# Splitting the last output tile of the experts phase into column halves, with its own semaphores for the final normalisation

A Trainium2 kernel in raw Bass, reviewed for correctness before it was run.

## The reference

~~~python
import numpy as np
import jax
import jax.numpy as jnp
def _softmax(x, axis=-1):
    return jax.nn.softmax(x, axis=axis)
def _gelu(x):
    return jax.nn.gelu(x, approximate=True)
def _silu(x):
    return jax.nn.silu(x)
def _sigmoid(x):
    return jax.nn.sigmoid(x)
def _layernorm(x, axis=-1, eps=1e-05):
    m = jnp.mean(x, axis=axis, keepdims=True)
    v = jnp.var(x, axis=axis, keepdims=True)
    return (x - m) / jnp.sqrt(v + eps)
def _scatter_add(tgt, idx, src, axis=0):
    return tgt.at[idx].add(src)
def _segment_sum(src, seg, n):
    return jax.ops.segment_sum(src, seg, n)
kernel_name = 'mk_seq_postln_d1_jaxref_r4_1d5d1b'
def setup_inputs(seed: int=0):
    np.random.seed(seed)
    _w = jnp.asarray
    def _L0_attn_setup():
        import jax, jax.numpy as jnp
        import numpy as np
        B, T, D = (1, 512, 512)
        H, DK, DV, M = (16, 64, 128, 64)
        KEY_DIM, VALUE_DIM = (H * DK, H * DV)
        EPS = 1e-05
        CLAMP_MIN, CLAMP_MAX = (-32.0, 32.0)
        XAVIER_GAIN = 2.0 ** (-2.5)
        def _chunk_abc(q, k, v, s):
            scale = q.shape[-1] ** (-0.5)
            z = jax.lax.cumlogsumexp(s, axis=2)
            g = jnp.exp(jnp.concatenate([z[:, :, :1], z[:, :, :-1]], axis=2) - z)
            p = jnp.exp(s - z)
            tfirst = lambda x: jnp.moveaxis(x, 2, 0)
            qT, kT, vT, pT, gT = map(tfirst, (q * scale, k, v, p, g))
            b, h = (q.shape[0], q.shape[1])
            hk0 = jnp.zeros((b, h, q.shape[-1], s.shape[-1]), q.dtype)
            def step_k(hk, x):
                q_t, k_t, p_t, g_t = x
                hk = hk * g_t[:, :, None, :] + k_t[..., None] * p_t[:, :, None, :]
                return (hk, jnp.einsum('bhk,bhkm->bhm', q_t, hk))
            _, okT = jax.lax.scan(step_k, hk0, (qT, kT, pT, gT))
            pvT = jax.nn.softmax(okT, axis=-1)
            hv0 = jnp.zeros((b, h, s.shape[-1], v.shape[-1]), q.dtype)
            def step_v(hv, x):
                pv_t, v_t, p_t, g_t = x
                hv = hv * g_t[..., None] + p_t[..., None] * v_t[:, :, None, :]
                return (hv, jnp.einsum('bhm,bhmv->bhv', pv_t, hv))
            _, ovT = jax.lax.scan(step_v, hv0, (pvT, vT, pT, gT))
            return jnp.moveaxis(ovT, 0, 2)
        key = jax.random.key(seed)
        ks = jax.random.split(key, 8)
        def w(k, fan_in, fan_out):
            std = XAVIER_GAIN * np.sqrt(2.0 / (fan_in + fan_out))
            return jax.random.normal(k, (fan_in, fan_out), jnp.float32) * std
        return {'hidden_states': jax.random.normal(ks[0], (B, T, D), jnp.float32), 'Wq': w(ks[1], D, KEY_DIM), 'Wk': w(ks[2], D, KEY_DIM), 'Wv': w(ks[3], D, VALUE_DIM), 'Wg': w(ks[4], D, VALUE_DIM), 'Ws': w(ks[5], D, H * M), 'Wo': w(ks[6], VALUE_DIM, D), 'g_norm_weight': jnp.ones((DV,), jnp.float32)}
    _L0_attn_in = _L0_attn_setup()
    def _L0_ffn_setup():
        import jax, jax.numpy as jnp
        import numpy as np
        B, S, D, K, R = (4, 512, 512, 8, 64)
        key = jax.random.key(seed)
        ks = jax.random.split(key, 7)
        x = jax.random.normal(ks[0], (B, S, D), dtype=jnp.float32)
        U = jax.random.normal(ks[1], (K, D, R), dtype=jnp.float32) * 0.02
        V = jax.random.normal(ks[2], (K, R, D), dtype=jnp.float32) * 0.02
        W1 = jax.random.normal(ks[3], (D, D), dtype=jnp.float32) * 0.02
        b1 = jnp.zeros((D,), dtype=jnp.float32)
        W2 = jax.random.normal(ks[4], (D, K), dtype=jnp.float32) * 0.02
        b2 = jnp.zeros((K,), dtype=jnp.float32)
        return {'x': x, 'U': U, 'V': V, 'W1': W1, 'b1': b1, 'W2': W2, 'b2': b2}
    _L0_ffn_in = _L0_ffn_setup()
    _d = {'L0_attn_hidden_states': _L0_attn_in['hidden_states'], 'L0_attn_Wq': _L0_attn_in['Wq'], 'L0_attn_Wk': _L0_attn_in['Wk'], 'L0_attn_Wv': _L0_attn_in['Wv'], 'L0_attn_Wg': _L0_attn_in['Wg'], 'L0_attn_Ws': _L0_attn_in['Ws'], 'L0_attn_Wo': _L0_attn_in['Wo'], 'L0_attn_g_norm_weight': _L0_attn_in['g_norm_weight'], 'L0_ffn_U': _L0_ffn_in['U'], 'L0_ffn_V': _L0_ffn_in['V'], 'L0_ffn_W1': _L0_ffn_in['W1'], 'L0_ffn_b1': _L0_ffn_in['b1'], 'L0_ffn_W2': _L0_ffn_in['W2'], 'L0_ffn_b2': _L0_ffn_in['b2']}
    _x0 = _d['L0_attn_hidden_states']
    _d['L0_attn_hidden_states'] = jax.random.normal(jax.random.fold_in(jax.random.key(seed), 1), (4, 512, 512), dtype=_x0.dtype)
    del _x0
    return _d
def reference(L0_attn_hidden_states, L0_attn_Wq, L0_attn_Wk, L0_attn_Wv, L0_attn_Wg, L0_attn_Ws, L0_attn_Wo, L0_attn_g_norm_weight, L0_ffn_U, L0_ffn_V, L0_ffn_W1, L0_ffn_b1, L0_ffn_W2, L0_ffn_b2):
    def _L0_attn_ref(hidden_states, Wq, Wk, Wv, Wg, Ws, Wo, g_norm_weight):
        import jax, jax.numpy as jnp
        import numpy as np
        B, T, D = (1, 512, 512)
        H, DK, DV, M = (16, 64, 128, 64)
        KEY_DIM, VALUE_DIM = (H * DK, H * DV)
        EPS = 1e-05
        CLAMP_MIN, CLAMP_MAX = (-32.0, 32.0)
        XAVIER_GAIN = 2.0 ** (-2.5)
        def _chunk_abc(q, k, v, s):
            scale = q.shape[-1] ** (-0.5)
            z = jax.lax.cumlogsumexp(s, axis=2)
            g = jnp.exp(jnp.concatenate([z[:, :, :1], z[:, :, :-1]], axis=2) - z)
            p = jnp.exp(s - z)
            tfirst = lambda x: jnp.moveaxis(x, 2, 0)
            qT, kT, vT, pT, gT = map(tfirst, (q * scale, k, v, p, g))
            b, h = (q.shape[0], q.shape[1])
            hk0 = jnp.zeros((b, h, q.shape[-1], s.shape[-1]), q.dtype)
            def step_k(hk, x):
                q_t, k_t, p_t, g_t = x
                hk = hk * g_t[:, :, None, :] + k_t[..., None] * p_t[:, :, None, :]
                return (hk, jnp.einsum('bhk,bhkm->bhm', q_t, hk))
            _, okT = jax.lax.scan(step_k, hk0, (qT, kT, pT, gT))
            pvT = jax.nn.softmax(okT, axis=-1)
            hv0 = jnp.zeros((b, h, s.shape[-1], v.shape[-1]), q.dtype)
            def step_v(hv, x):
                pv_t, v_t, p_t, g_t = x
                hv = hv * g_t[..., None] + p_t[..., None] * v_t[:, :, None, :]
                return (hv, jnp.einsum('bhm,bhmv->bhv', pv_t, hv))
            _, ovT = jax.lax.scan(step_v, hv0, (pvT, vT, pT, gT))
            return jnp.moveaxis(ovT, 0, 2)
        b, t, _ = hidden_states.shape
        to_heads = lambda x, d: jnp.transpose(x.reshape(b, t, H, d), (0, 2, 1, 3))
        q = to_heads(hidden_states @ Wq, DK)
        k = to_heads(hidden_states @ Wk, DK)
        v = to_heads(hidden_states @ Wv, DV)
        s = jnp.clip(to_heads(hidden_states @ Ws, M), CLAMP_MIN, CLAMP_MAX)
        o = jnp.transpose(_chunk_abc(q, k, v, s), (0, 2, 1, 3))
        g = (hidden_states @ Wg).reshape(b, t, H, DV)
        o = o * jax.lax.rsqrt(jnp.mean(jnp.square(o), axis=-1, keepdims=True) + EPS) * g_norm_weight
        o = o * (g * jax.nn.sigmoid(g))
        return o.reshape(b, t, VALUE_DIM) @ Wo
    def _L0_ffn_ref(x, U, V, W1, b1, W2, b2):
        import jax, jax.numpy as jnp
        import numpy as np
        B, S, D, K, R = (4, 512, 512, 8, 64)
        h = jax.nn.relu(jnp.einsum('bsd,de->bse', x, W1) + b1)
        alpha = jax.nn.softmax(jnp.einsum('bse,ek->bsk', h, W2) + b2, axis=-1)
        vx = jnp.einsum('krd,bsd->bskr', V, x)
        uvx = jnp.einsum('kdr,bskr->bskd', U, vx)
        out = jnp.einsum('bsk,bskd->bsd', alpha, uvx)
        return out
    x = L0_attn_hidden_states
    x = _layernorm(x + _L0_attn_ref(x, L0_attn_Wq, L0_attn_Wk, L0_attn_Wv, L0_attn_Wg, L0_attn_Ws, L0_attn_Wo, L0_attn_g_norm_weight), axis=-1)
    x = _layernorm(x + _L0_ffn_ref(x, L0_ffn_U, L0_ffn_V, L0_ffn_W1, L0_ffn_b1, L0_ffn_W2, L0_ffn_b2), axis=-1)
    return x
_drawn_inputs = setup_inputs
def setup_inputs(seed=0):
    import zlib
    import numpy as np
    out = dict(_drawn_inputs(seed))
    spreads = {'L0_attn_g_norm_weight': (1.0, 0.6), 'L0_ffn_b1': (0.0, 0.8), 'L0_ffn_b2': (0.0, 0.8)}
    factors = {'L0_attn_Wq': 8.0,
     'L0_attn_Wk': 8.0,
     'L0_attn_Wv': 4.831,
     'L0_attn_Wg': 4.809,
     'L0_attn_Ws': 8.0,
     'L0_attn_Wo': 4.804,
     'L0_ffn_W1': 8.0,
     'L0_ffn_W2': 8.0}
    for name, (base, spread) in spreads.items():
        noise = np.random.default_rng([zlib.crc32(name.encode()), seed]).standard_normal(out[name].shape)
        drawn = base * np.exp(spread * noise) if base else spread * noise
        out[name] = jnp.asarray(drawn.astype(out[name].dtype))
    for name, factor in factors.items():
        out[name] = (out[name] * factor).astype(out[name].dtype)
    return out
~~~

## The kernel before

This version passed the check below.

Parts that the change does not touch are left out, as marked.

~~~python
from contextlib import ExitStack
import concourse.bass as bass
from concourse import mybir
from concourse.alu_op_type import AluOpType as ALU
ACT = mybir.ActivationFunctionType
F32 = mybir.dt.float32
F32R = mybir.dt.float32r
AX_X = mybir.AxisListType.X
P = 128
BANK = 512
B, T, D = 4, 512, 512
H, DK, DV, M = 16, 64, 128, 64
R_KEEP, K_EXP, R_EXP = 128, 8, 64
CLAMP = 32.0
EPS = 1e-5
KT = D // P
PAIRS = H // 2
CH = T // P
CELLS = PAIRS * B
VW = 2 * DV
NT = B * CH
KR = K_EXP * R_EXP
# ... lines 23 to 33 left out
P_USES = ["vg0", "vg1", "wo0", "wo1", "wo2", "wo3", "vg2", "vg3", "s", "q", "k", "a0", "a1"]
AHEAD = ("s", "q", "k", "a0", "a1")
# ... lines 36 to 49 left out
class Carried:
    def __init__(self, nc, ctx):
        self.nc = nc
        def sb(name, shape, dt=F32):
            return ctx.enter_context(nc.sbuf_tensor(name, shape, dt))
        def sem(name):
            return ctx.enter_context(nc.semaphore(name))
# ... lines 57 to 69 left out
        with ExitStack() as early:
            def later(name, shape, dt=F32):
                return early.enter_context(nc.sbuf_tensor(name, shape, dt))
# ... lines 73 to 79 left out
        self.later_tiles = 11
    def tile(self, g, t):
        return self.acc[:, g * CH + t, :]
    def prep_part(self, n, which):
# ... lines 84 to 98 left out
    def prep_low(self, dve, n, bank_):
        dve.wait_ge(self.prep_hi, n + 1)
        self.nc.vector.tensor_tensor(self.prep_part(n, 1), bank_[:], self.prep_part(n, 0).bitcast(F32),
                                     ALU.subtract).then_inc(self.prep_lo, 1)
    def w1_high(self, act, kt):
        if kt == 0:
            act.wait_ge(self.w1_in, 16)
        self.nc.scalar.activation(self.w1[0][:, kt, :], self.w1_raw[:, kt, :], ACT.Copy).then_inc(self.w1_hi_done, 1)
    def w1_low(self, pool, kt):
        pool.wait_ge(self.w1_hi_done, kt + 1)
        self.nc.gpsimd.tensor_tensor(self.w1[1][:, kt, :], self.w1_raw[:, kt, :],
                                     self.w1[0][:, kt, :].bitcast(F32), ALU.subtract).then_inc(self.w1_lo_done, 1)
    def norm1_stats(self, dve, g):
        for t in range(CH):
            self.nc.vector.bn_stats(out=self.st1[:, t, :], in_=self.tile(g, t)).then_inc(self.stats1, 1)
            dve.wait_ge(self.stats1, g * CH + t + 1)
            self.nc.vector.bn_aggr(out=self.mv1[:, t, :], in_=self.st1[:, t, :]).then_inc(self.moments1, 1)
        dve.wait_ge(self.moments1, (g + 1) * CH)
        self.nc.vector.tensor_scalar(self.va1[:], self.mv1[:, :, 1], EPS, None, ALU.add).then_inc(self.var1, 1)
    def norm1_rstd(self, pool, g):
        pool.wait_ge(self.var1, g + 1)
        self.nc.gpsimd.tensor_tensor(self.rs1[:], self.va1[:], self.minus_half[:, 0:CH],
                                     ALU.pow).then_inc(self.rstd1, 1)
    def norm1_apply(self, dve, g):
        dve.wait_ge(self.rstd1, g + 1)
        for t in range(CH):
            self.nc.vector.tensor_scalar(self.tile(g, t), self.tile(g, t), self.mv1[:, t, 0:1], self.rs1[:, t:t + 1],
                                         ALU.subtract, ALU.mult).then_inc(self.x1_done, 1)
    def x_turn(self, pe, g, kt, bank_):
        pe.wait_ge(self.x1_done, (g + 1) * CH)
        for t in range(CH):
            last = self.nc.tensor.transpose(bank_[:, t * P:(t + 1) * P], self.tile(g, t)[:, kt * P:(kt + 1) * P],
# ... lines 131 to 135 left out
    def x_low(self, dve, g, kt, bank_):
        dve.wait_ge(self.x_hi, g * KT + kt + 1)
        self.nc.vector.tensor_tensor(self.x1t[1][:, kt, :], bank_[:], self.x1t[0][:, kt, :].bitcast(F32),
                                     ALU.subtract).then_inc(self.x_lo, 1)
def build(nc, x, Wq, Wk, Wv, Wg, Ws, Wo, g_norm, U, V, W1, b1, W2, b2, out):
    with ExitStack() as whole:
# ... lines 142 to 144 left out
def attention(nc, car, x, Wq, Wk, Wv, Wg, Ws, Wo, g_norm, U, V, W1, b1, b2):
    acc, ident, minus_half = car.acc, car.ident, car.minus_half
    ctx = ExitStack()
    with ctx:
        def sb(name, shape, dt=F32):
            return ctx.enter_context(nc.sbuf_tensor(name, shape, dt))
        def bank(name):
            return ctx.enter_context(nc.psum_tensor(name, [P, BANK], F32))
        def sem(name):
            return ctx.enter_context(nc.semaphore(name))
# ... lines 155 to 180 left out
        with ExitStack() as early:
            v_hi = early.enter_context(nc.sbuf_tensor("v_hi", [P, CH - 1, VW], F32R))
            v_lo = early.enter_context(nc.sbuf_tensor("v_lo", [P, CH - 1, VW], F32R))
            e_tok_hi = early.enter_context(nc.sbuf_tensor("e_tok_hi", [P, CH - 1, P], F32R))
            e_tok_lo = early.enter_context(nc.sbuf_tensor("e_tok_lo", [P, CH - 1, P], F32R))
# ... lines 186 to 199 left out
        PB = [bank("p0"), bank("p1")]
        TB = [bank("t0"), bank("t1")]
        SB = [bank("s0"), bank("s1")]
        OB = bank("o")
        XB = bank("xb")
        XTB = [SB[1], SB[0], OB, XB]
        E_BANK, K_BANK, RZ_BANK, Y_BANK, PZ_BANK = TB[0], SB[1], TB[0], (TB[1], TB[0]), TB[1]
        O_BANK = (OB, TB[1])
# ... lines 208 to 242 left out
        def tokens(c):
            return slice(c * P, (c + 1) * P)
        def load_piece(sp, J, name, i):
            slot = raw[:, i % 3, :]
            if name == "sqk":
                w = (Ws, Wq, Wk)[i]
                src = w.rearrange("(k p) n -> p k n", p=P)[:, :, bass.ds(J * P, P)]
                sp.dma_start(slot.rearrange("p (k n) -> p k n", k=KT), src).then_inc(raw_in[i % 3], 16)
            elif name == "vg":
                kt = i - 3
                for half, w in ((0, Wv), (1, Wg)):
                    src = w[kt * P:(kt + 1) * P, bass.ds(J * VW, VW)]
                    sp.dma_start(slot[:, half * VW:(half + 1) * VW], src).then_inc(raw_in[i % 3], 16)
            else:
                h = i - 7
                src = Wo[bass.ds(J * VW + h * DV, DV), :]
                sp.dma_start(slot, src).then_inc(raw_in[i % 3], 16)
        LANDED = {0: (0, 1), 3: (0, 3), 6: (0, 5), 1: (1, 1), 4: (1, 3), 7: (1, 4), 2: (2, 1), 5: (2, 3), 8: (2, 4)}
        PER_PAIR = (5, 4, 4)
# ... lines 262 to 273 left out
        PREP = [bank_v0, bank_v1, TB[0], XB, SB[1], SB[0], bank_v0, bank_v1]
# ... lines 275 to 278 left out
        @block.sync
        def _(sp):
            xv = x.rearrange("b (n p) d -> b p n d", p=P)
            for c in range(CH):
                sp.dma_start(acc[:, c, :], xv[0, :, c, :]).then_inc(x0_in[c], 16)
            for i in range(3):
                load_piece(sp, 0, name_of(i), i)
            sp.dma_start(gn[:, 0:1], g_norm.rearrange("(p a) -> p a", a=1)).then_inc(gn_in, 16)
            for b in range(1, B - 1):
                sp.dma_start(acc[:, b * CH:(b + 1) * CH, :], xv[b]).then_inc(x_in[b], 16)
            for i in range(3, 9):
                sp.wait_ge(w_lo_done, i - 2)
                load_piece(sp, 0, name_of(i), i)
                if i == 5:
                    sp.dma_start(acc[:, (B - 1) * CH:B * CH, :], xv[B - 1]).then_inc(x_in[B - 1], 16)
            for J in range(1, PAIRS):
                for i in range(9):
                    if i == 0:
                        sp.wait_ge(w_lo_done, J * 7)
                    elif i < 3:
                        sp.wait_ge(wo_lo_done, J * 2 + (i - 2))
                    else:
                        sp.wait_ge(w_lo_done, J * 7 + (i - 2))
                    load_piece(sp, J, name_of(i), i)
            sp.wait_ge(vg_proj, CH * (CELLS - B + 1))
            sp.dma_start(car.v_raw[:], V.rearrange("k r d -> (k r) d").rearrange("(a p) d -> p a d", p=P)).then_inc(car.v_in, 16)
            for kt in range(KT):
                sp.dma_start(car.u_raw[:, kt, :, :],
                             U.rearrange("k (a p) r -> a p k r", p=P)[kt]).then_inc(car.u_in, 16)
            sp.wait_ge(vg_proj, CH * (CELLS - B + 2))
            sp.dma_start(car.w1_raw[:], W1.rearrange("(a p) n -> p a n", p=P)).then_inc(car.w1_in, 16)
            for n in range(KT):
                sp.dma_start(car.b1_col[:, n:n + 1],
                             b1[n * P:(n + 1) * P].rearrange("(p a) -> p a", a=1)).then_inc(car.small_in, 16)
            sp.dma_start(car.b2_row[:], b2.partition_broadcast(P)).then_inc(car.small_in, 16)
        def split_low(pool, J, i):
            pool.wait_ge(w_hi_done, J * 7 + (i + 1))
            nc.gpsimd.tensor_tensor(part(i, 1), raw[:, i % 3, :], part(i, 0).bitcast(F32),
                                    ALU.subtract).then_inc(w_lo_done, 1)
        def cell_gpsimd(pool, cell, J=None, last=False):
            if J is not None:
                for i in range(3):
                    split_low(pool, J, i)
            if last:
                car.norm1_rstd(pool, 0)
            pool.wait_ge(e_tok_hi_done, cell.count(1, 1))
            nc.gpsimd.tensor_tensor(e_tok_lo[:].rearrange("p c (h m) -> p c h m", h=2), e_tok[:, 0:CH - 1, 1:3, :],
                                    e_tok_hi[:].rearrange("p c (h m) -> p c h m", h=2).bitcast(F32),
                                    ALU.subtract).then_inc(e_tok_lo_done, 1)
            for c in range(CH - 1):
                pool.wait_ge(v_hi_done, cell.count(CH - 1, c + 1))
                nc.gpsimd.tensor_tensor(v_lo[:, c, :], v_tok[:, c, :], v_hi[:, c, :].bitcast(F32),
                                        ALU.subtract).then_inc(v_lo_done, 1)
            if J is not None:
                for i in range(3, 7):
                    split_low(pool, J, i)
            pool.wait_ge(ovar_done, cell.count(1, 1))
            nc.gpsimd.tensor_tensor(orstd[:], ovar[:], minus_half[:], ALU.pow).then_inc(orstd_done, 1)
        @block.gpsimd
        def _(pool):
            pool.wait_ge(own_done, 2)
            nc.gpsimd.affine_select(out=ident[:], in_=ident[:], compare_op=ALU.not_equal, fill=1.0, base=0,
                                    pattern=[[-1, P]], channel_multiplier=1).then_inc(const_done, 1)
            nc.gpsimd.affine_select(out=causal[:], in_=causal[:], compare_op=ALU.is_ge, fill=0.0, base=0,
                                    pattern=[[1, P]], channel_multiplier=-1).then_inc(const_done, 1)
            nc.gpsimd.memset(minus_half[:], -0.5).then_inc(const_done, 1)
            for i in range(7):
                split_low(pool, 0, i)
            pool.wait_ge(const_done, 3)
            cell_gpsimd(pool, Cell(None, 0))
            for n in range(1, CELLS - 1):
# ... lines 350 to 491 left out
        def sums_vector(dve, m):
            dve.wait_ge(e_done, m.count(1, 1))
            e = e_t[:, m.b % 2, :]
            nc.vector.tensor_tensor_scan(rz_t[:], e, e, 0.0, ALU.add, ALU.bypass).then_inc(z_done, 1)
        def inverse_vector(dve, m):
            dve.wait_ge(z_done, m.count(1, 1))
            nc.vector.reciprocal(rz_t[:], rz_t[:]).then_inc(rz_done, 1)
        def scores_kept(dve, m, h):
            bk, _ = p_turn(m.shifted(-1), f"a{h}")
            dve.wait_ge(scores, m.count(2, h + 1))
            nc.vector.tensor_tensor(
                ws_t[:, :, h, :], PB[bk][:].rearrange("p (c t) -> p c t", c=CH),
                causal[:].rearrange("p (a t) -> p a t", a=1).broadcast_to([P, CH, P]),
                ALU.mult).then_inc(scores_masked, 1)
        def weights_kept(dve, cell, h):
            dve.wait_ge(weights, cell.count(2, h + 1))
            nc.vector.tensor_tensor(
                ww_t[:, :, h, :], SB[h][:].rearrange("p (c t) -> p c t", c=CH),
                causal[:].rearrange("p (a t) -> p a t", a=1).broadcast_to([P, CH, P]),
                ALU.mult).then_inc(weights_masked, 1)
        def gate_vector(dve, cell, c):
            bk, _ = p_turn(cell, f"vg{c}")
# ... lines 514 to 516 left out
            nc.vector.scalar_tensor_tensor(out=gate[:, c, :], in0=th[:, c % 2, :], scalar=1.0,
                                           in1=PB[bk][:, VW:2 * VW], op0=ALU.add,
                                           op1=ALU.mult).then_inc(gate_done, 1)
        def y_vector(dve, prev):
            dve.wait_ge(orstd_done, prev.count(1, 1))
            dve.wait_ge(gate_done, prev.count(CH, CH))
            for c in range(CH):
                for h in range(2):
                    g = c * 2 + h
                    nc.vector.scalar_tensor_tensor(
                        out=y[:, c, h, :], in0=O_BANK[h][:, c * DV:(c + 1) * DV],
                        scalar=orstd[:, g:g + 1], in1=gate[:, c, h * DV:(h + 1) * DV],
                        op0=ALU.mult, op1=ALU.mult).then_inc(y_done, 1)
        def y_low(dve, cell, half):
            prev = cell.shifted(-1)
            dve.wait_ge(yt_hi_done, prev.count(2, half + 1))
            nc.vector.tensor_tensor(yt_lo[:, half, :, :, :].rearrange("p c h t -> p (c h t)"), Y_BANK[half][:],
                                    yt_hi[:, half, :, :, :].rearrange("p c h t -> p (c h t)").bitcast(F32),
                                    ALU.subtract).then_inc(yt_lo_done, 1)
        def kept(dve, cell, c, summed, done, dst, src, rows_own):
            dve.wait_ge(summed, cell.count(CH - 1, c + 1))
            nc.vector.tensor_tensor(dst, src, rows_own, ALU.mult).then_inc(done, 1)
        def add_rows(dve, cell, c):
            prev = cell.shifted(-1)
            bk, _ = p_turn(cell, f"wo{c}")
            a = acc[:, prev.batch * CH + c, :]
            dve.wait_ge(rows, prev.count(CH, c + 1))
            nc.vector.tensor_tensor(a, PB[bk][:], a, ALU.add).then_inc(added, 1)
        def low_rows(dve, J):
            for i in (7, 8):
                dve.wait_ge(wo_hi_done, J * 2 + (i - 6))
                nc.vector.scalar_tensor_tensor(out=part(i, 1), in0=raw[:, i % 3, :], scalar=gn[:, 1:2],
                                               in1=part(i, 0).bitcast(F32), op0=ALU.mult,
                                               op1=ALU.subtract).then_inc(wo_lo_done, 1)
        def cell_vector(dve, cell, wo_J=None, last=False):
            nxt = cell.shifted(1)
# ... lines 553 to 568 left out
            nc.vector.tensor_tensor(flat, OB[:], rz_tok[:].rearrange("p c n -> p (c n)"),
                                    ALU.mult).then_inc(ok_scaled, 1)
            dve.wait_ge(ok_scaled, cell.count(1, 1))
            nc.vector.tensor_reduce(top[:], groups, AX_X, ALU.max).then_inc(top_done, 1)
# ... lines 573 to 575 left out
            nc.vector.tensor_tensor(groups, groups,
                                    top[:].rearrange("p (g a) -> p g a", a=1).broadcast_to([P, 2 * CH, M]),
                                    ALU.subtract).then_inc(ok_less_top, 1)
            if not first(cell):
                add_rows(dve, cell, 1)
            dve.wait_ge(exp_done, cell.count(1, 1))
            nc.vector.tensor_tensor(pz[:].rearrange("p c h m -> p (c h m)"), flat,
                                    rz_tok[:].rearrange("p c n -> p (c n)"), ALU.mult).then_inc(pz_done, 1)
            if not first(cell):
                add_rows(dve, cell, 2)
            nc.vector.tensor_reduce(esum[:], groups, AX_X, ALU.add).then_inc(esum_done, 1)
            dve.wait_ge(esum_done, cell.count(1, 1))
            nc.vector.scalar_tensor_tensor(out=esq[:], in0=esum[:], scalar=EPS, in1=esum[:], op0=ALU.mult,
                                           op1=ALU.mult).then_inc(esq_done, 1)
            if not first(cell):
                add_rows(dve, cell, 3)
# ... lines 592 to 622 left out
            nc.vector.scalar_tensor_tensor(out=ovar[:], in0=osq[:], scalar=1.0 / DV, in1=esq[:], op0=ALU.mult,
                                           op1=ALU.add).then_inc(ovar_done, 1)
        @block.vector
        def _(dve):
# ... lines 627 to 633 left out
            def x_low(b):
                for kt in range(KT):
                    g = b * KT + kt
                    dve.wait_ge(xt_hi_done, g + 1)
                    nc.vector.tensor_tensor(xt_lo[b][:, kt, :], XTB[g % 4][:], xt_hi[b][:, kt, :].bitcast(F32),
                                            ALU.subtract).then_inc(xt_lo_done, 1)
            m = Cell(None, 0)
            x_low(0)
# ... lines 642 to 673 left out
        def wait_read(pe, read, before):
            if before is not None:
                its_cell, use = before
                done, per_cell, k = read[use]
                pe.wait_ge(done, its_cell.count(per_cell, k))
        def split_product(out_, terms, done=None):
            n = len(terms)
            for k, ((lh, ll), (rh, rl)) in enumerate(terms):
                nc.tensor.matmul(out_, lh, rh, start=(k == 0), stop=False)
                nc.tensor.matmul(out_, lh, rl, start=False, stop=False)
                last = nc.tensor.matmul(out_, ll, rh, start=False, stop=(k == n - 1))
            return last if done is None else last.then_inc(done, 1)
        def feature_proj(pe, m, i, done, turning=False):
            bk, before = p_turn(m.shifted(-1), "sqk"[i])
# ... lines 688 to 835 left out
        def _(pe):
# ... lines 837 to 845 left out
            for b in range(1, B):
                pe.wait_ge(x_in[b], 16)
                for kt in range(KT):
# ... lines 849 to 851 left out
                    for c in range(CH):
                        mm = nc.tensor.transpose(XTB[g % 4][:, tokens(c)], acc[:, b * CH + c, kt * P:(kt + 1) * P], ident[:])
                    mm.then_inc(xt_turned, 1)
                if b < 3:
# ... lines 856 to 869 left out
            turned_y(pe, tail, 1)
            car.x_turn(pe, 0, 3, X1[3])
            pe.wait_ge(car.prep_lo, 2 * KT)
            for c in range(CH):
                output_rows(pe, tail, c)
def experts(nc, car, W2, out):
    G = B
    acc, ident, tile = car.acc, car.ident, car.tile
    (w1_hi, w1_lo), (vt_hi, vt_lo), (ut_hi, ut_lo), (x1t_hi, x1t_lo) = car.w1, car.vt, car.ut, car.x1t
    ctx = ExitStack()
    with ctx:
        def sb(name, shape, dt=F32):
            return ctx.enter_context(nc.sbuf_tensor(name, shape, dt))
        def sem(name):
            return ctx.enter_context(nc.semaphore(name))
        sb("carried", [P, car.later_tiles, KT * D])
        w2_pad = sb("w2_pad", [P, KT, P], F32R)
        ht = sb("ht", [P, KT, T])
        w = sb("w", [P, CH, K_EXP, R_EXP])
        wt_hi, wt_lo = sb("wt_hi", [P, CH, KT, P], F32R), sb("wt_lo", [P, CH, KT, P], F32R)
        alpha = sb("alpha", [P, CH, K_EXP])
        a_top, a_sum = sb("a_top", [P, CH]), sb("a_sum", [P, CH])
        st2, mv2 = sb("st2", [P, CH, 6]), sb("mv2", [P, CH, 2])
        va2, rs2 = sb("va2", [P, CH]), sb("rs2", [P, CH])
        w2_raw = sb("w2_raw", [P, KT, K_EXP])
        ht_hi, ht_lo = sb("ht_hi", [P, KT, T], F32R), sb("ht_lo", [P, KT, T], F32R)
        lt = sb("lt", [P, T])
        AB = [ctx.enter_context(nc.psum_tensor(f"a{i}", [P, BANK], F32)) for i in range(4)]
        LB = ctx.enter_context(nc.psum_tensor("l", [P, BANK], F32))
        XT = [ctx.enter_context(nc.psum_tensor(f"xt{i}", [P, BANK], F32)) for i in range(2)]
        WT = [ctx.enter_context(nc.psum_tensor("wt", [P, BANK], F32)), LB]
        w2_in, out_sent, zeroed = sem("w2_in"), sem("out_sent"), sem("zeroed")
        stats2, moments2, var2, rstd2, x2_done = sem("stats2"), sem("moments2"), sem("var2"), sem("rstd2"), sem("x2_done")
        h_proj, h_done, logits, vx = sem("h_proj"), sem("h_done"), sem("logits"), sem("vx")
        w2_hi_done, w2_lo_done = sem("w2_hi_done"), sem("w2_lo_done")
        h_hi_done, h_lo_done = sem("h_hi_done"), sem("h_lo_done")
        logits_t, lt_done, a_joined = sem("logits_t"), sem("lt_done"), sem("a_joined")
        a_biased, a_topped, a_less_top, a_exp = sem("a_biased"), sem("a_topped"), sem("a_less_top"), sem("a_exp")
        a_summed, a_inverse, alpha_done = sem("a_summed"), sem("a_inverse"), sem("alpha_done")
        w_done, w_turned, w_hi, w_lo = sem("w_done"), sem("w_turned"), sem("w_hi"), sem("w_lo")
        rows, added = sem("f_rows"), sem("f_added")
        NORM2 = ([slice(0, CH)], [slice(t, t + 1) for t in range(CH)])
        block = ctx.enter_context(nc.Block())
        @block.sync
        def _(sp):
            sp.wait_ge(zeroed, 1)
            sp.dma_start(w2_raw[:], W2.rearrange("(a p) n -> p a n", p=P)).then_inc(w2_in, 16)
            ov = out.rearrange("b (t p) d -> p b t d", p=P)
            for g in range(G):
                for t in range(CH):
                    sp.wait_ge(x2_done, g * CH + t + 1)
                    sp.dma_start(ov[:, g, t, :], acc[:, g * CH + t, :]).then_inc(out_sent, 16)
            sp.wait_ge(out_sent, 16 * G * CH)
        @block.gpsimd
        def _(pool):
            for g in range(1, G + 1):
                if g < G:
                    car.norm1_rstd(pool, g)
                for n in range(KT):
                    pool.wait_ge(h_hi_done, (g - 1) * KT + n + 1)
                    nc.gpsimd.tensor_tensor(ht_lo[:, n, :], ht[:, n, :], ht_hi[:, n, :].bitcast(F32),
                                            ALU.subtract).then_inc(h_lo_done, 1)
                for i, tiles in enumerate(NORM2[g == G]):
                    pool.wait_ge(var2, g + i)
                    nc.gpsimd.tensor_tensor(rs2[:, tiles], va2[:, tiles], car.minus_half[:, tiles],
                                            ALU.pow).then_inc(rstd2, 1)
        PE_TURNS = [("w", 0), ("w", 1), ("x", 0), ("x", 1), ("w", 2), ("x", 2), ("w", 3), ("x", 3)]
        @block.scalar
        def _(act):
            act.wait_ge(car.small_in, 16 * (KT + 1))
            def group(g, last):
                for n in range(KT):
                    act.wait_ge(h_proj, g * KT + n + 1)
                    nc.scalar.activation(ht[:, n, :], AB[n][:], ACT.Relu, bias=car.b1_col[:, n:n + 1]).then_inc(h_done, 1)
                    act.wait_ge(h_done, g * KT + n + 1)
                    nc.scalar.activation(ht_hi[:, n, :], ht[:, n, :], ACT.Copy).then_inc(h_hi_done, 1)
                if g == 0:
                    act.wait_ge(w2_in, 16)
                    nc.scalar.activation(w2_pad[:, :, 0:K_EXP], w2_raw[:], ACT.Copy).then_inc(w2_hi_done, 1)
                act.wait_ge(logits_t, g + 1)
                nc.scalar.activation(lt[:], LB[:], ACT.Copy).then_inc(lt_done, 1)
                act.wait_ge(a_less_top, g + 1)
                nc.scalar.activation(alpha[:], alpha[:], ACT.Exp).then_inc(a_exp, 1)
                for kind, k in PE_TURNS:
                    if kind == "w":
                        act.wait_ge(w_turned, g * CH + k + 1)
                        nc.scalar.activation(wt_hi[:, k, :, :].rearrange("p a t -> p (a t)"),
                                             WT[k % 2][:], ACT.Copy).then_inc(w_hi, 1)
                    elif not last:
                        car.x_high(act, g + 1, k, XT[k % 2])
            for g in range(G):
                group(g, g == G - 1)
        @block.vector
        def _(dve):
            nc.vector.memset(w2_pad[:].bitcast(F32), 0.0).then_inc(zeroed, 1)
            def add_tile(g, t):
                dve.wait_ge(rows, g * CH + t + 1)
                nc.vector.tensor_tensor(tile(g, t), AB[t][:], tile(g, t), ALU.add).then_inc(added, 1)
                dve.wait_ge(added, g * CH + t + 1)
                nc.vector.bn_stats(out=st2[:, t, :], in_=tile(g, t)).then_inc(stats2, 1)
                dve.wait_ge(stats2, g * CH + t + 1)
                nc.vector.bn_aggr(out=mv2[:, t, :], in_=st2[:, t, :]).then_inc(moments2, 1)
            def var_plus_eps(g, tiles):
                dve.wait_ge(moments2, g * CH + tiles.stop)
                nc.vector.tensor_scalar(va2[:, tiles], mv2[:, tiles, 1], EPS, None, ALU.add).then_inc(var2, 1)
            def norm2(g, i, tiles):
                dve.wait_ge(rstd2, g + i + 1)
                for t in range(tiles.start, tiles.stop):
                    nc.vector.tensor_scalar(tile(g, t), tile(g, t), mv2[:, t, 0:1], rs2[:, t:t + 1],
                                            ALU.subtract, ALU.mult).then_inc(x2_done, 1)
            def group(g, last):
                if not last:
                    car.norm1_stats(dve, g + 1)
                    car.norm1_apply(dve, g + 1)
                if g > 0:
                    norm2(g - 1, 0, NORM2[0][0])
                if g == 0:
                    dve.wait_ge(w2_hi_done, 1)
                    nc.vector.tensor_tensor(w2_pad[:, :, K_EXP:2 * K_EXP], w2_raw[:], w2_pad[:, :, 0:K_EXP].bitcast(F32),
                                            ALU.subtract).then_inc(w2_lo_done, 1)
                dve.wait_ge(logits, g + 1)
                by_token = WT[0][:].rearrange("p (t n) -> p t n", t=CH)
                nc.vector.tensor_tensor(alpha[:], by_token[:, :, 0:K_EXP],
                                        car.b2_row[:].rearrange("p (a k) -> p a k", a=1).broadcast_to([P, CH, K_EXP]),
                                        ALU.add).then_inc(a_joined, 1)
                dve.wait_ge(a_joined, g + 1)
                nc.vector.tensor_tensor(alpha[:], by_token[:, :, K_EXP:2 * K_EXP], alpha[:],
                                        ALU.add).then_inc(a_biased, 1)
                dve.wait_ge(a_biased, g + 1)
                nc.vector.tensor_reduce(a_top[:], alpha[:], AX_X, ALU.max).then_inc(a_topped, 1)
                dve.wait_ge(a_topped, g + 1)
                nc.vector.tensor_tensor(alpha[:], alpha[:],
                                        a_top[:].rearrange("p (t a) -> p t a", a=1).broadcast_to([P, CH, K_EXP]),
                                        ALU.subtract).then_inc(a_less_top, 1)
                dve.wait_ge(a_exp, g + 1)
                nc.vector.tensor_reduce(a_sum[:], alpha[:], AX_X, ALU.add).then_inc(a_summed, 1)
                dve.wait_ge(a_summed, g + 1)
                nc.vector.reciprocal(a_sum[:], a_sum[:]).then_inc(a_inverse, 1)
                dve.wait_ge(a_inverse, g + 1)
                nc.vector.tensor_tensor(alpha[:], alpha[:],
                                        a_sum[:].rearrange("p (t a) -> p t a", a=1).broadcast_to([P, CH, K_EXP]),
                                        ALU.mult).then_inc(alpha_done, 1)
                dve.wait_ge(alpha_done, g + 1)
                def weighted(t):
                    dve.wait_ge(vx, g * CH + t + 1)
                    nc.vector.tensor_tensor(
                        w[:, t, :, :], AB[t][:].rearrange("p (k r) -> p k r", k=K_EXP),
                        alpha[:, t, :].rearrange("p (k a) -> p k a", a=1).broadcast_to([P, K_EXP, R_EXP]),
                        ALU.mult).then_inc(w_done, 1)
                def w_low(k):
                    dve.wait_ge(w_hi, g * CH + k + 1)
                    nc.vector.tensor_tensor(wt_lo[:, k, :, :].rearrange("p a t -> p (a t)"), WT[k % 2][:],
                                            wt_hi[:, k, :, :].rearrange("p a t -> p (a t)").bitcast(F32),
                                            ALU.subtract).then_inc(w_lo, 1)
                for t in range(3):
                    weighted(t)
                w_low(0)
                w_low(1)
                weighted(3)
                if last:
                    w_low(2)
                    for t, tiles in enumerate(NORM2[1]):
                        add_tile(g, t)
                        var_plus_eps(g, tiles)
                        if t == 0:
                            w_low(3)
                        else:
                            norm2(g, t - 1, NORM2[1][t - 1])
                    norm2(g, CH - 1, NORM2[1][CH - 1])
                else:
                    for kind, k in PE_TURNS[2:]:
                        if kind == "w":
                            w_low(k)
                        else:
                            car.x_low(dve, g + 1, k, XT[k % 2])
                    for t in range(CH):
                        add_tile(g, t)
                    var_plus_eps(g, NORM2[0][0])
            for g in range(G):
                group(g, g == G - 1)
        @block.tensor
        def _(pe):
            def split_product(out_, terms, done):
                n = len(terms)
                for k, ((lh, ll), (rh, rl)) in enumerate(terms):
                    nc.tensor.matmul(out_, lh, rh, start=(k == 0), stop=False)
                    nc.tensor.matmul(out_, lh, rl, start=False, stop=False)
                    last = nc.tensor.matmul(out_, ll, rh, start=False, stop=(k == n - 1))
                last.then_inc(done, 1)
            def tokens(t):
                return slice(t * P, (t + 1) * P)
            def blocks(bank_, blks, done):
                for i, blk in enumerate(blks):
                    mm = nc.tensor.transpose(bank_[:, tokens(i)], blk, ident[:])
                mm.then_inc(done, 1)
            pe.wait_ge(car.w1_lo_done, KT)
            def group(g, last):
                pe.wait_ge(car.x_lo, (g + 1) * KT)
                for n in range(KT):
                    if g > 0:
                        pe.wait_ge(added, (g - 1) * CH + n + 1)
                    split_product(AB[n][:], [((w1_hi[:, kt, tokens(n)], w1_lo[:, kt, tokens(n)]),
                                              (x1t_hi[:, kt, :], x1t_lo[:, kt, :])) for kt in range(KT)], h_proj)
                def vx_tile(t):
                    pe.wait_ge(h_done, g * KT + t + 1)
                    split_product(AB[t][:], [((x1t_hi[:, kt, tokens(t)], x1t_lo[:, kt, tokens(t)]),
                                              (vt_hi[:, kt, :], vt_lo[:, kt, :])) for kt in range(KT)], vx)
                vx_tile(0)
# ... lines 1078 to 1084 left out
                def turn_one(i):
                    kind, k = PE_TURNS[i]
                    if kind == "w":
                        pe.wait_ge(w_done, g * CH + k + 1)
                        if g * CH + k >= 2:
                            pe.wait_ge(w_lo, g * CH + k - 1)
                        blocks(WT[k % 2], [w[:, k, 2 * n:2 * n + 2, :].rearrange("p k r -> p (k r)") for n in range(KT)],
                               w_turned)
                    elif not last:
                        if k >= 2:
                            pe.wait_ge(car.x_lo, (g + 1) * KT + k - 1)
                        car.x_turn(pe, g + 1, k, XT[k % 2])
                def out_tile(t):
                    pe.wait_ge(w_lo, g * CH + t + 1)
                    split_product(AB[t][:], [((wt_hi[:, t, n, :], wt_lo[:, t, n, :]),
                                              (ut_hi[:, n, :], ut_lo[:, n, :])) for n in range(KT)], rows)
                vx_tile(1)
                pe.wait_ge(lt_done, g + 1)
                blocks(WT[0], [lt[:, tokens(t)] for t in range(CH)], logits)
                vx_tile(2)
                turn_one(0)
                turn_one(1)
                vx_tile(3)
                turn_one(2)
                turn_one(3)
                out_tile(0)
                turn_one(4)
                turn_one(5)
                out_tile(1)
                turn_one(6)
                turn_one(7)
                out_tile(2)
                out_tile(3)
            for g in range(G):
                group(g, g == G - 1)
_INS = ["L0_attn_hidden_states", "L0_attn_Wq", "L0_attn_Wk", "L0_attn_Wv", "L0_attn_Wg", "L0_attn_Ws", "L0_attn_Wo",
        "L0_attn_g_norm_weight", "L0_ffn_U", "L0_ffn_V", "L0_ffn_W1", "L0_ffn_b1", "L0_ffn_W2", "L0_ffn_b2"]
_OUT = (B, T, D)
def kernel(**inputs):
    import numpy as _np
    import concourse.bacc as _bacc
    from concourse import mybir as _mybir
    from concourse.bass_utils import run_bass_kernel_spmd as _run
    nc = _bacc.Bacc("TRN2", target_bir_lowering=False, num_devices=1)
    arrays, args = {}, []
    for name in _INS:
        a = _np.ascontiguousarray(inputs[name])
        arrays[f"in_{name}"] = a
        args.append(nc.dram_tensor(f"in_{name}", a.shape, _mybir.dt.from_np(a.dtype), kind="ExternalInput").ap())
    args.append(nc.dram_tensor("out", _OUT, _mybir.dt.float32, kind="ExternalOutput").ap())
    build(nc, *args)
    r = _run(nc, [arrays], core_ids=[0])
    return r.results[0]["out"]
~~~

## The change

The change shortens the kernel's tail. The last token tile of the last batch is produced as two 256-column products, so the vector engine can add the residual and take `bn_stats` of the first half while the tensor engine computes the second. The two sets of statistics are joined by one `bn_aggr`, and the tile is normalised and stored half by half so that the first store starts early. The other tiles keep their path, and the last group's reciprocal deviations move to a semaphore of their own.

~~~diff
--- before.py
+++ after.py
@@ -890,8 +890,9 @@
         alpha = sb("alpha", [P, CH, K_EXP])
         a_top, a_sum = sb("a_top", [P, CH]), sb("a_sum", [P, CH])
         st2, mv2 = sb("st2", [P, CH, 6]), sb("mv2", [P, CH, 2])
         va2, rs2 = sb("va2", [P, CH]), sb("rs2", [P, CH])
+        st_last = sb("st_last", [P, 2, 6])
         w2_raw = sb("w2_raw", [P, KT, K_EXP])
         ht_hi, ht_lo = sb("ht_hi", [P, KT, T], F32R), sb("ht_lo", [P, KT, T], F32R)
         lt = sb("lt", [P, T])
         AB = [ctx.enter_context(nc.psum_tensor(f"a{i}", [P, BANK], F32)) for i in range(4)]
@@ -907,20 +908,25 @@
         a_biased, a_topped, a_less_top, a_exp = sem("a_biased"), sem("a_topped"), sem("a_less_top"), sem("a_exp")
         a_summed, a_inverse, alpha_done = sem("a_summed"), sem("a_inverse"), sem("alpha_done")
         w_done, w_turned, w_hi, w_lo = sem("w_done"), sem("w_turned"), sem("w_hi"), sem("w_lo")
         rows, added = sem("f_rows"), sem("f_added")
-        NORM2 = ([slice(0, CH)], [slice(t, t + 1) for t in range(CH)])
+        last_rows, last_added, last_stats, last_rstd = (
+            sem("last_rows"), sem("last_added"), sem("last_stats"), sem("last_rstd"))
+        HALVES = (slice(0, D // 2), slice(D // 2, D))
         block = ctx.enter_context(nc.Block())
         @block.sync
         def _(sp):
             sp.wait_ge(zeroed, 1)
             sp.dma_start(w2_raw[:], W2.rearrange("(a p) n -> p a n", p=P)).then_inc(w2_in, 16)
             ov = out.rearrange("b (t p) d -> p b t d", p=P)
             for g in range(G):
-                for t in range(CH):
+                for t in range(CH - (g == G - 1)):
                     sp.wait_ge(x2_done, g * CH + t + 1)
                     sp.dma_start(ov[:, g, t, :], acc[:, g * CH + t, :]).then_inc(out_sent, 16)
-            sp.wait_ge(out_sent, 16 * G * CH)
+            for i, cols in enumerate(HALVES):
+                sp.wait_ge(x2_done, G * CH + i)
+                sp.dma_start(ov[:, G - 1, CH - 1, cols], acc[:, G * CH - 1, cols]).then_inc(out_sent, 16)
+            sp.wait_ge(out_sent, 16 * (G * CH + 1))
         @block.gpsimd
         def _(pool):
             for g in range(1, G + 1):
                 if g < G:
@@ -928,12 +934,15 @@
                 for n in range(KT):
                     pool.wait_ge(h_hi_done, (g - 1) * KT + n + 1)
                     nc.gpsimd.tensor_tensor(ht_lo[:, n, :], ht[:, n, :], ht_hi[:, n, :].bitcast(F32),
                                             ALU.subtract).then_inc(h_lo_done, 1)
-                for i, tiles in enumerate(NORM2[g == G]):
-                    pool.wait_ge(var2, g + i)
-                    nc.gpsimd.tensor_tensor(rs2[:, tiles], va2[:, tiles], car.minus_half[:, tiles],
-                                            ALU.pow).then_inc(rstd2, 1)
+                if g < G:
+                    pool.wait_ge(var2, g)
+                    nc.gpsimd.tensor_tensor(rs2[:], va2[:], car.minus_half[:, 0:CH], ALU.pow).then_inc(rstd2, 1)
+            for t in range(CH):
+                pool.wait_ge(var2, G + t)
+                nc.gpsimd.tensor_tensor(rs2[:, t:t + 1], va2[:, t:t + 1], car.minus_half[:, t:t + 1],
+                                        ALU.pow).then_inc(last_rstd, 1)
         PE_TURNS = [("w", 0), ("w", 1), ("x", 0), ("x", 1), ("w", 2), ("x", 2), ("w", 3), ("x", 3)]
         @block.scalar
         def _(act):
             act.wait_ge(car.small_in, 16 * (KT + 1))
@@ -968,22 +977,35 @@
                 dve.wait_ge(added, g * CH + t + 1)
                 nc.vector.bn_stats(out=st2[:, t, :], in_=tile(g, t)).then_inc(stats2, 1)
                 dve.wait_ge(stats2, g * CH + t + 1)
                 nc.vector.bn_aggr(out=mv2[:, t, :], in_=st2[:, t, :]).then_inc(moments2, 1)
-            def var_plus_eps(g, tiles):
-                dve.wait_ge(moments2, g * CH + tiles.stop)
-                nc.vector.tensor_scalar(va2[:, tiles], mv2[:, tiles, 1], EPS, None, ALU.add).then_inc(var2, 1)
-            def norm2(g, i, tiles):
-                dve.wait_ge(rstd2, g + i + 1)
-                for t in range(tiles.start, tiles.stop):
-                    nc.vector.tensor_scalar(tile(g, t), tile(g, t), mv2[:, t, 0:1], rs2[:, t:t + 1],
-                                            ALU.subtract, ALU.mult).then_inc(x2_done, 1)
+            def var_plus_eps(g, first_tile=0, tiles=CH):
+                dve.wait_ge(moments2, g * CH + first_tile + tiles)
+                nc.vector.tensor_scalar(va2[:, first_tile:first_tile + tiles], mv2[:, first_tile:first_tile + tiles, 1],
+                                        EPS, None, ALU.add).then_inc(var2, 1)
+            def norm2(g, t, cols=slice(0, D)):
+                whole_tile = tile(g, t)
+                nc.vector.tensor_scalar(whole_tile[:, cols], whole_tile[:, cols], mv2[:, t, 0:1], rs2[:, t:t + 1],
+                                        ALU.subtract, ALU.mult).then_inc(x2_done, 1)
+            def norm2_last(t, cols):
+                dve.wait_ge(last_rstd, t + 1)
+                for c in cols:
+                    norm2(G - 1, t, c)
+            def add_half(i):
+                whole_tile = tile(G - 1, CH - 1)
+                dve.wait_ge(last_rows, i + 1)
+                nc.vector.tensor_tensor(whole_tile[:, HALVES[i]], AB[CH - 1][:, HALVES[i]], whole_tile[:, HALVES[i]],
+                                        ALU.add).then_inc(last_added, 1)
+                dve.wait_ge(last_added, i + 1)
+                nc.vector.bn_stats(out=st_last[:, i, :], in_=whole_tile[:, HALVES[i]]).then_inc(last_stats, 1)
             def group(g, last):
                 if not last:
                     car.norm1_stats(dve, g + 1)
                     car.norm1_apply(dve, g + 1)
                 if g > 0:
-                    norm2(g - 1, 0, NORM2[0][0])
+                    dve.wait_ge(rstd2, g)
+                    for t in range(CH):
+                        norm2(g - 1, t)
                 if g == 0:
                     dve.wait_ge(w2_hi_done, 1)
                     nc.vector.tensor_tensor(w2_pad[:, :, K_EXP:2 * K_EXP], w2_raw[:], w2_pad[:, :, 0:K_EXP].bitcast(F32),
                                             ALU.subtract).then_inc(w2_lo_done, 1)
@@ -1027,25 +1049,31 @@
                 w_low(1)
                 weighted(3)
                 if last:
                     w_low(2)
-                    for t, tiles in enumerate(NORM2[1]):
+                    for t in range(CH - 1):
                         add_tile(g, t)
-                        var_plus_eps(g, tiles)
+                        var_plus_eps(g, t, 1)
                         if t == 0:
                             w_low(3)
                         else:
-                            norm2(g, t - 1, NORM2[1][t - 1])
-                    norm2(g, CH - 1, NORM2[1][CH - 1])
+                            norm2_last(t - 1, [slice(0, D)])
+                    add_half(0)
+                    norm2_last(CH - 2, [slice(0, D)])
+                    add_half(1)
+                    dve.wait_ge(last_stats, 2)
+                    nc.vector.bn_aggr(out=mv2[:, CH - 1, :], in_=st_last[:]).then_inc(moments2, 1)
+                    var_plus_eps(g, CH - 1, 1)
+                    norm2_last(CH - 1, HALVES)
                 else:
                     for kind, k in PE_TURNS[2:]:
                         if kind == "w":
                             w_low(k)
                         else:
                             car.x_low(dve, g + 1, k, XT[k % 2])
                     for t in range(CH):
                         add_tile(g, t)
-                    var_plus_eps(g, NORM2[0][0])
+                    var_plus_eps(g)
             for g in range(G):
                 group(g, g == G - 1)
         @block.tensor
         def _(pe):
@@ -1113,9 +1141,16 @@
                 out_tile(1)
                 turn_one(6)
                 turn_one(7)
                 out_tile(2)
-                out_tile(3)
+                if not last:
+                    out_tile(3)
+                else:
+                    pe.wait_ge(w_lo, G * CH)
+                    for cols in HALVES:
+                        split_product(AB[3][:, cols], [((wt_hi[:, 3, n, :], wt_lo[:, 3, n, :]),
+                                                        (ut_hi[:, n, cols], ut_lo[:, n, cols])) for n in range(KT)],
+                                      last_rows)
             for g in range(G):
                 group(g, g == G - 1)
 _INS = ["L0_attn_hidden_states", "L0_attn_Wq", "L0_attn_Wk", "L0_attn_Wv", "L0_attn_Wg", "L0_attn_Ws", "L0_attn_Wo",
         "L0_attn_g_norm_weight", "L0_ffn_U", "L0_ffn_V", "L0_ffn_W1", "L0_ffn_b1", "L0_ffn_W2", "L0_ffn_b2"]
~~~

## The check

The check is the build for the chip, then a run in the instruction-level simulator with its race detector on. The run must end, and the outputs must be finite and agree with the reference within bounds. The ways it can end:

A. it passes
B. a data race: two accesses to the same memory (SBUF, PSUM or DRAM) that nothing orders, a PSUM bank conflict among them
C. a semaphore race: a wait that different increments can meet, or an increment or clear that is not ordered with a wait and can change what the wait sees
D. deadlock or hang: instructions wait on each other for ever, whether the build finds the cycle, the simulator stops, or the run times out
E. NaN or inf turns up in an output or on the way
F. wrong values: finite, but they differ from the reference by more than the check allows
G. a read of memory that was never written or still holds another tile's data, or an access out of bounds
H. the build refuses the kernel: no space, an operand or instruction that the hardware rules do not allow, or a check of the builder such as low-precision accumulation
I. the chip stops the program with an error

## The review, before the run

**AB[3] in the last group (least trusted).** Before, `out_tile(3)` filled the whole bank, raised `rows` once, and only then did the vector engine read it. Now the tensor engine runs `for cols in HALVES: split_product(AB[3][:, cols], ..., last_rows)` with no wait between the halves.

The vector engine starts `add_half(0)` at `dve.wait_ge(last_rows, 1)`. It reads `AB[CH - 1][:, HALVES[0]]` while the twelve matmuls of half 1 write columns 256..511. `last_added` is waited on only by the vector engine itself, so nothing orders this read against those writes.

The bytes are disjoint, but a [P, 512] fp32 tensor is exactly one 2 KiB bank, and both accesses span all four quadrants. The Trainium skill's PSUM page says a tensor-engine write and a vector-engine read in one bank and quadrant collide even at disjoint columns, and that guarding must be by bank. The overlap is the purpose of the change, so it is not a rare timing case. A detector that works by bank reports it; one that works only by byte does not. In the visible experts code, other PSUM results are handed over a whole bank at a time.

**Accumulation bits.** The second half's `start=True` clears the written bits of the whole bank but not its data. Half 0's group has already stopped, so its sums stay. The transposes already pack four writes into one bank. Safe.

**Earlier use of AB[3].** `weighted(3)` reads it before `w_low(3)` on the same engine, and the tensor engine waits `pe.wait_ge(w_lo, G * CH)`, which is 16. Safe.

**`rows`, `added`, `stats2`.** The last group raises each three times, to 15. Its waits are 13, 14 and 15. The next-group wait on `added` never exceeds 12. Safe.

**`moments2`.** `add_tile` brings it to 15 and the new `bn_aggr` to 16. `var_plus_eps(g, 3, 1)` waits 12+3+1 = 16. Safe.

**`var2`, `rstd2`, `last_rstd`.** Groups 0 to 2 give `var2` = 3, and the last four tiles give 4 to 7. The pool waits `G + t` = 4 to 7. `rstd2` reaches 3 against waits 1 to 3. `last_rstd` reaches 4 against waits 1 to 4. Safe.

**`x2_done` and `out_sent`.** There are 12 + 3 + 2 = 17 normalisations. The halves wait for 16 and 17. There are 17 stores, and the final wait is 16 × 17 = 272. Each half store reads only columns already normalised. Safe.

**Deadlock.** In the last group the vector engine runs `w_low(2)`, tile 0, `w_low(3)`, tiles 1 and 2, then the halves. The tensor engine needs `w_lo` of 13, 14, 15, 16 for its products and 14 before turning w3. Each value is raised before the vector engine waits on its result. `norm2_last(2)` needs `var2` = 6, raised earlier. No cycle.

**Same-engine hazards.** `last_added` is waited before each `bn_stats`, `last_stats` ≥ 2 before `bn_aggr`, and `moments2` and `last_rstd` before the final normalisation. `rs2` and `va2` are rewritten only after the earlier group's handshake. Safe.

**Shapes and numerics.** `st_last` is [P, 2, 6], and both records are written before aggregation. The two halves have equal counts of 256, so joining them gives the moments of 512. `ut_hi[:, n, cols]` matches the 256 output columns. The DMA slices are [128, 256] on both sides. Nothing is read unwritten.

**Space.** `st_last` adds 48 bytes per partition, placed after `carried`, so the inherited tiles do not move. Four more semaphores are a small addition. Low risk.

The only suspicion left open is the unordered use of AB[3] by two engines.

Chances: A 0.24, B 0.68, C 0.01, D 0.01, E 0.01, F 0.02, G 0.01, H 0.01, I 0.01.

Forecast: B

## The result

The version failed with a data race.

~~~text
PsumBankConflict: PSUM bank conflict (core 0): DVE READ(a3) and the earlier PE WRITE(a3) both use PSUM bank 3, partitions 0-31, and nothing orders them: the earlier instruction is PE instruction #6748 and engine DVE is only synchronized with PE instructions through #6736. Two engines may not access one 2048-byte PSUM bank within the same 32-partition quadrant at the same time, reads included and whether or not their bytes overlap (here partitions 0-127 on PE and 0-127 on DVE): the bank is one single-ported RAM per partition and the hardware does not arbitrate. On trn2 the NEFF runs to completion and NRT reports TRAINIUM_NC_ERROR_TYPE_PSUM_COLLISION (NRT_EXEC_COMPLETED_WITH_ERR, code 1004), a colliding read can return corrupted data and a colliding Activation or DVE write is mostly dropped; measured for every pairing of a PE write, an Activation read or write and a DVE read or write in one block, clean across quadrants and across banks. Order the two with a semaphore wait, or put them on different banks. (neuron-cc's scheduler fences such pairs, in a pass concourse does not run; Tile serializes the accesses to each PSUM bank.)
Prior Instruction I-14135 :  PE Matmult out=[dt.float32@a3_set+256:[[512, 128], [1, 256]]] in=[dt.float32r@ut_hi_set+1792:[[2048, 128], [1, 256]], dt.float32r@wt_lo_set+1920:[[2048, 128], [1, 128]]] start_tensor_calc=False stop_tensor_calc=True tile_size=(128, 128) tile_position=(0, 0)  update:S[last_rows]++1
Current Instruction I-13252 : DVE TensorTensor wait:S[last_rows]>=1 out=[dt.float32@acc_set+7680:[[8192, 128], [1, 256]]] in=[dt.float32@a3_set:[[512, 128], [1, 256]], dt.float32@acc_set+7680:[[8192, 128], [1, 256]]] op=AluOpType.add  update:S[last_added]++1
~~~

## The repair

A later version passed the same check. Against the failing version:

~~~diff
--- before.py
+++ after.py
@@ -987,19 +987,19 @@
                 nc.vector.tensor_scalar(whole_tile[:, cols], whole_tile[:, cols], mv2[:, t, 0:1], rs2[:, t:t + 1],
                                         ALU.subtract, ALU.mult).then_inc(x2_done, 1)
             def norm2_last(t, cols):
                 dve.wait_ge(last_rstd, t + 1)
                 for c in cols:
                     norm2(G - 1, t, c)
             def add_half(i):
                 whole_tile = tile(G - 1, CH - 1)
                 dve.wait_ge(last_rows, i + 1)
-                nc.vector.tensor_tensor(whole_tile[:, HALVES[i]], AB[CH - 1][:, HALVES[i]], whole_tile[:, HALVES[i]],
+                nc.vector.tensor_tensor(whole_tile[:, HALVES[i]], (AB[CH - 1], XT[0])[i][:, HALVES[i]], whole_tile[:, HALVES[i]],
                                         ALU.add).then_inc(last_added, 1)
                 dve.wait_ge(last_added, i + 1)
                 nc.vector.bn_stats(out=st_last[:, i, :], in_=whole_tile[:, HALVES[i]]).then_inc(last_stats, 1)
             def group(g, last):
                 if not last:
                     car.norm1_stats(dve, g + 1)
                     car.norm1_apply(dve, g + 1)
                 if g > 0:
                     dve.wait_ge(rstd2, g)
@@ -1140,21 +1140,21 @@
                 turn_one(5)
                 out_tile(1)
                 turn_one(6)
                 turn_one(7)
                 out_tile(2)
                 if not last:
                     out_tile(3)
                 else:
                     pe.wait_ge(w_lo, G * CH)
-                    for cols in HALVES:
-                        split_product(AB[3][:, cols], [((wt_hi[:, 3, n, :], wt_lo[:, 3, n, :]),
-                                                        (ut_hi[:, n, cols], ut_lo[:, n, cols])) for n in range(KT)],
+                    for half_bank, cols in zip((AB[3], XT[0]), HALVES):
+                        split_product(half_bank[:, cols], [((wt_hi[:, 3, n, :], wt_lo[:, 3, n, :]),
+                                                          (ut_hi[:, n, cols], ut_lo[:, n, cols])) for n in range(KT)],
                                       last_rows)
             for g in range(G):
                 group(g, g == G - 1)
 _INS = ["L0_attn_hidden_states", "L0_attn_Wq", "L0_attn_Wk", "L0_attn_Wv", "L0_attn_Wg", "L0_attn_Ws", "L0_attn_Wo",
         "L0_attn_g_norm_weight", "L0_ffn_U", "L0_ffn_V", "L0_ffn_W1", "L0_ffn_b1", "L0_ffn_W2", "L0_ffn_b2"]
 _OUT = (B, T, D)
 def kernel(**inputs):
     import numpy as _np
     import concourse.bacc as _bacc
~~~

## Which parts matter

Each of these was run through the same check:

- only the part of the repair at lines 996 to 996 (from `nc.vector.tensor_tensor(whole_tile[:, HALVES[i]], AB[CH - 1][:, HALVES`) of the failing version: failed with a data race, as before
- only the part of the repair at lines 1149 to 1151 (from `for cols in HALVES:`) of the failing version: gave wrong values ("output 0 (4, 512, 512): relative error 7.842e-02 (under 2e-2 is asked for); farthest at (3, 412, 437): -1.912090539932251 for -0.06366527080535889")

## Why

The fault lies in how the last output tile is handed from the tensor engine to the vector engine. In the failing version the tensor engine runs, with no wait inside the loop:

`for cols in HALVES:`
`split_product(AB[3][:, cols], ...`

Each `split_product` has `KT` = 4 terms of three matmuls, so each half is twelve matmuls. The last matmul of each half increments `last_rows`. For this tile, the first increment shows only that columns 0 to 255 are finished.

The vector engine waits for exactly that: `dve.wait_ge(last_rows, i + 1)`, which is 1 for `i` = 0. It then reads `AB[CH - 1][:, HALVES[0]]`. The tensor engine is meanwhile free to write columns 256 to 511 of the same tensor. `last_added` is incremented after the read, but the tensor engine never waits on it.

The columns are disjoint, but the bank is shared. `AB[3]` is `[P, BANK]` in fp32, which is 512 × 4 = 2048 bytes per partition, one whole bank. Both accesses cover partitions 0 to 127, so all four quadrants are shared as well.

The tool's numbers match this count.
- The vector engine is synchronized through PE instruction #6736, and the conflicting write is #6748. The difference is 12, the length of one half.
- The write goes to `a3_set+256`, has `stop_tensor_calc=True` and updates `last_rows`.
- Its operand offsets are `ut_hi_set+1792` = 3 × 512 + 256 and `wt_lo_set+1920` = 3 × 512 + 3 × 128. The first is term 3 in the second half of the columns, the second is tile 3, term 3.
- So it is the final matmul of half 1, while `last_rows` ≥ 1 vouches only for half 0.

The repair gives half 1 a bank of its own. On the tensor side, `for half_bank, cols in zip((AB[3], XT[0]), HALVES):` writes half 1 to `XT[0]`. On the vector side, `(AB[CH - 1], XT[0])[i][:, HALVES[i]]` reads it from there. While `add_half(0)` reads `a3`, the tensor engine writes `xt0`, so the overlap remains and no bank is shared. `add_half(1)` waits for `last_rows` ≥ 2, when half 1 is complete. This is a cure, not a silenced check.

`XT[0]` is free at that point in the visible code. The last group makes no x turns (`elif not last:`). The tensor engine also opened the group with `pe.wait_ge(car.x_lo, (g + 1) * KT)`, 16 for `g` = 3. That wait follows the last `car.x_low` read of the bank, which itself waits for `x_hi`.

The runs of parts show that both edits are needed, for different reasons.
- The vector line alone still failed with the race. Both halves still went to `AB[3]`, and `add_half(0)` still read it.
- The tensor lines alone gave wrong values with no race reported. The tensor side is therefore what removes the conflict.
- In that run the vector engine took half 1 from columns 256 to 511 of `AB[3]`, which half 1 no longer wrote. By the code they still held the product of `vx_tile(3)`, because starting half 0 clears written bits and not data.
- The farthest element, (3, 412, 437), fits: token 412 = 3 × 128 + 28 is in tile 3 of batch 3, and column 437 is in the second half.

The rest of the change, with its statistics, semaphore counts and split stores, stays in the passing version and has no part in the fault.

Two other orderings are not run: waiting for `last_rows` ≥ 2 before either half, or having the tensor engine wait for `last_added` ≥ 1 between halves. By the code, either would order the conflict. The first would give up the overlap. The second would keep the first add apart from the second half's matmuls, while `bn_stats` of the first half, which reads SBUF, could still run beside them. The evidence does not show whether the split saves time, nor how far the two accesses overlapped in simulated time.

## On a chip

Yes, wherever the two accesses overlap in time, which nothing in the failing version prevents. The Trainium skill's PSUM page reports that a tensor-engine write and a vector-engine read in one bank and quadrant at the same time raise `PSUM_COLLISION` even at disjoint columns, end with status 1004, and mostly give the reader wrong data. The tool message names the same error and code and says that a colliding read can return corrupted data; no chip run of this kernel is shown.

## The review in hindsight

The review was right in both letter and place. The deciding step was to look past the disjoint columns: "The bytes are disjoint, but a [P, 512] fp32 tensor is exactly one 2 KiB bank, and both accesses span all four quadrants." It had already noted that `last_added` is waited on only by the vector engine, so nothing held back the matmuls of half 1. It also counted those as twelve, the gap between #6736 and #6748 in the tool message.

It rightly kept this apart from the accumulation question. The second `start=True` clears bits and leaves data, which is safe and has nothing to do with the conflict. The passing version keeps every count that the review closed as safe, so those closures are consistent with the runs.

The one doubt that the review states in favour of a pass is about the detector: "A detector that works by bank reports it; one that works only by byte does not." The code could not settle that doubt, but the description of the check spoke to it: outcome B names "a PSUM bank conflict among them". The message confirms that the detector works by bank and quadrant.

## What to carry to other kernels

When a change lets a reader start on part of a PSUM tile while the tensor engine fills the rest, compare the accesses by bank and 32-partition quadrant, not by column. A semaphore raised after the first part says nothing of the matmuls that follow it into the same bank. To keep the overlap, look for another bank for the second part, check that every earlier access to it by any engine is ordered before the new write, and change the writer and the reader together: moving only the writer here gave finite wrong values, and moving only the reader left the race.
